# Ordering of the rotation-table slice and the residual seed in the attention loop of a raw-Bass cosformer plus top-2 MoE block

A Trainium2 kernel in raw Bass, reviewed for correctness before it was run.

## The reference

~~~python
import numpy as np
import jax
import jax.numpy as jnp
def _softmax(x, axis=-1):
    return jax.nn.softmax(x, axis=axis)
def _gelu(x):
    return jax.nn.gelu(x, approximate=True)
def _silu(x):
    return jax.nn.silu(x)
def _sigmoid(x):
    return jax.nn.sigmoid(x)
def _layernorm(x, axis=-1, eps=1e-05):
    m = jnp.mean(x, axis=axis, keepdims=True)
    v = jnp.var(x, axis=axis, keepdims=True)
    return (x - m) / jnp.sqrt(v + eps)
def _scatter_add(tgt, idx, src, axis=0):
    return tgt.at[idx].add(src)
def _segment_sum(src, seg, n):
    return jax.ops.segment_sum(src, seg, n)
kernel_name = 'mk_seq_preln_d1_jaxref_r8_a9350a'
def setup_inputs(seed: int=0):
    np.random.seed(seed)
    _w = jnp.asarray
    def _L0_attn_setup():
        import math
        import jax, jax.numpy as jnp
        import numpy as np
        NHEAD = 16
        HEAD_DIM = 64
        D_MODEL = 128
        B, T = (2, 512)
        def _cosformer(x, Wq, bq, Wk, bk, Wv, bv, Wo, bo):
            Bsz, Tlen, _ = x.shape
            H, dh = (NHEAD, HEAD_DIM)
            Q = (x @ Wq + bq).reshape(Bsz, Tlen, H, dh)
            K = (x @ Wk + bk).reshape(Bsz, Tlen, H, dh)
            V = (x @ Wv + bv).reshape(Bsz, Tlen, H, dh)
            Qp = jax.nn.relu(Q)
            Kp = jax.nn.relu(K)
            angles = math.pi / (2.0 * Tlen) * jnp.arange(Tlen, dtype=jnp.float32)
            cosw = jnp.cos(angles)[None, :, None, None]
            sinw = jnp.sin(angles)[None, :, None, None]
            Qc, Qs = (Qp * cosw, Qp * sinw)
            Kc, Ks = (Kp * cosw, Kp * sinw)
            tm = lambda a: jnp.moveaxis(a, 1, 0)
            Qc, Qs, Kc, Ks, Vt = (tm(Qc), tm(Qs), tm(Kc), tm(Ks), tm(V))
            S0 = jnp.zeros((Bsz, H, dh, dh), dtype=x.dtype)
            z0 = jnp.zeros((Bsz, H, dh), dtype=x.dtype)
            def step(carry, inp):
                S_cos, S_sin, z_cos, z_sin = carry
                qc, qs, kc, ks_, v = inp
                S_cos = S_cos + kc[..., :, None] * v[..., None, :]
                S_sin = S_sin + ks_[..., :, None] * v[..., None, :]
                z_cos = z_cos + kc
                z_sin = z_sin + ks_
                num = jnp.einsum('bhi,bhij->bhj', qc, S_cos) + jnp.einsum('bhi,bhij->bhj', qs, S_sin)
                den = jnp.sum(qc * z_cos + qs * z_sin, axis=-1)
                den = jnp.maximum(den, 1e-06)[..., None]
                return ((S_cos, S_sin, z_cos, z_sin), num / den)
            _, out = jax.lax.scan(step, (S0, S0, z0, z0), (Qc, Qs, Kc, Ks, Vt))
            out = jnp.moveaxis(out, 0, 1).reshape(Bsz, Tlen, H * dh)
            return out @ Wo + bo
        key = jax.random.key(seed)
        ks = jax.random.split(key, 9)
        HD = NHEAD * HEAD_DIM
        s_in = 1.0 / math.sqrt(D_MODEL)
        s_out = 1.0 / math.sqrt(HD)
        return {'x': jax.random.normal(ks[0], (B, T, D_MODEL), dtype=jnp.float32), 'Wq': jax.random.normal(ks[1], (D_MODEL, HD), dtype=jnp.float32) * s_in, 'bq': jnp.zeros((HD,), dtype=jnp.float32), 'Wk': jax.random.normal(ks[2], (D_MODEL, HD), dtype=jnp.float32) * s_in, 'bk': jnp.zeros((HD,), dtype=jnp.float32), 'Wv': jax.random.normal(ks[3], (D_MODEL, HD), dtype=jnp.float32) * s_in, 'bv': jnp.zeros((HD,), dtype=jnp.float32), 'Wo': jax.random.normal(ks[4], (HD, D_MODEL), dtype=jnp.float32) * s_out, 'bo': jnp.zeros((D_MODEL,), dtype=jnp.float32)}
    _L0_attn_in = _L0_attn_setup()
    def _L0_ffn_setup():
        import jax, jax.numpy as jnp
        import numpy as np
        B, S, D, E, F, TOP_K = (4, 256, 128, 8, 512, 2)
        key = jax.random.key(seed)
        k0, k1, k2, k3 = jax.random.split(key, 4)
        init = lambda k, shape, fan: (jax.random.normal(k, shape, jnp.float32) / np.sqrt(fan)).astype(jnp.float32)
        return {'x': jax.random.normal(k0, (B, S, D), jnp.float32), 'gate_w': init(k1, (D, E), D), 'w1': init(k2, (E, D, F), D), 'b1': jnp.zeros((E, F), jnp.float32), 'w2': init(k3, (E, F, D), F), 'b2': jnp.zeros((E, D), jnp.float32)}
    _L0_ffn_in = _L0_ffn_setup()
    _d = {'L0_attn_x': _L0_attn_in['x'], 'L0_attn_Wq': _L0_attn_in['Wq'], 'L0_attn_bq': _L0_attn_in['bq'], 'L0_attn_Wk': _L0_attn_in['Wk'], 'L0_attn_bk': _L0_attn_in['bk'], 'L0_attn_Wv': _L0_attn_in['Wv'], 'L0_attn_bv': _L0_attn_in['bv'], 'L0_attn_Wo': _L0_attn_in['Wo'], 'L0_attn_bo': _L0_attn_in['bo'], 'L0_ffn_gate_w': _L0_ffn_in['gate_w'], 'L0_ffn_w1': _L0_ffn_in['w1'], 'L0_ffn_b1': _L0_ffn_in['b1'], 'L0_ffn_w2': _L0_ffn_in['w2'], 'L0_ffn_b2': _L0_ffn_in['b2']}
    _x0 = _d['L0_attn_x']
    _d['L0_attn_x'] = jax.random.normal(jax.random.fold_in(jax.random.key(seed), 1), (1, 2048, 128), dtype=_x0.dtype)
    del _x0
    return _d
def reference(L0_attn_x, L0_attn_Wq, L0_attn_bq, L0_attn_Wk, L0_attn_bk, L0_attn_Wv, L0_attn_bv, L0_attn_Wo, L0_attn_bo, L0_ffn_gate_w, L0_ffn_w1, L0_ffn_b1, L0_ffn_w2, L0_ffn_b2):
    def _L0_attn_ref(x, Wq, bq, Wk, bk, Wv, bv, Wo, bo):
        import math
        import jax, jax.numpy as jnp
        import numpy as np
        NHEAD = 16
        HEAD_DIM = 64
        D_MODEL = 128
        B, T = (2, 512)
        def _cosformer(x, Wq, bq, Wk, bk, Wv, bv, Wo, bo):
            Bsz, Tlen, _ = x.shape
            H, dh = (NHEAD, HEAD_DIM)
            Q = (x @ Wq + bq).reshape(Bsz, Tlen, H, dh)
            K = (x @ Wk + bk).reshape(Bsz, Tlen, H, dh)
            V = (x @ Wv + bv).reshape(Bsz, Tlen, H, dh)
            Qp = jax.nn.relu(Q)
            Kp = jax.nn.relu(K)
            angles = math.pi / (2.0 * Tlen) * jnp.arange(Tlen, dtype=jnp.float32)
            cosw = jnp.cos(angles)[None, :, None, None]
            sinw = jnp.sin(angles)[None, :, None, None]
            Qc, Qs = (Qp * cosw, Qp * sinw)
            Kc, Ks = (Kp * cosw, Kp * sinw)
            tm = lambda a: jnp.moveaxis(a, 1, 0)
            Qc, Qs, Kc, Ks, Vt = (tm(Qc), tm(Qs), tm(Kc), tm(Ks), tm(V))
            S0 = jnp.zeros((Bsz, H, dh, dh), dtype=x.dtype)
            z0 = jnp.zeros((Bsz, H, dh), dtype=x.dtype)
            def step(carry, inp):
                S_cos, S_sin, z_cos, z_sin = carry
                qc, qs, kc, ks_, v = inp
                S_cos = S_cos + kc[..., :, None] * v[..., None, :]
                S_sin = S_sin + ks_[..., :, None] * v[..., None, :]
                z_cos = z_cos + kc
                z_sin = z_sin + ks_
                num = jnp.einsum('bhi,bhij->bhj', qc, S_cos) + jnp.einsum('bhi,bhij->bhj', qs, S_sin)
                den = jnp.sum(qc * z_cos + qs * z_sin, axis=-1)
                den = jnp.maximum(den, 1e-06)[..., None]
                return ((S_cos, S_sin, z_cos, z_sin), num / den)
            _, out = jax.lax.scan(step, (S0, S0, z0, z0), (Qc, Qs, Kc, Ks, Vt))
            out = jnp.moveaxis(out, 0, 1).reshape(Bsz, Tlen, H * dh)
            return out @ Wo + bo
        return _cosformer(x, Wq, bq, Wk, bk, Wv, bv, Wo, bo)
    def _L0_ffn_ref(x, gate_w, w1, b1, w2, b2):
        import jax, jax.numpy as jnp
        import numpy as np
        B, S, D, E, F, TOP_K = (4, 256, 128, 8, 512, 2)
        b, s, d = x.shape
        e = gate_w.shape[1]
        xf = x.reshape(-1, d)
        t = xf.shape[0]
        logits = xf @ gate_w
        top_w, top_idx = jax.lax.top_k(logits, TOP_K)
        top_w = jax.nn.softmax(top_w.astype(jnp.float32), axis=-1).astype(x.dtype)
        combine = jnp.zeros((t, e), x.dtype).at[jnp.arange(t)[:, None], top_idx].add(top_w)
        h = jax.nn.gelu(jnp.einsum('td,edf->tef', xf, w1) + b1, approximate=False)
        y = jnp.einsum('tef,efd->ted', h, w2) + b2
        out = jnp.einsum('ted,te->td', y, combine)
        return out.reshape(b, s, d)
    x = L0_attn_x
    x = x + _L0_attn_ref(_layernorm(x, axis=-1), L0_attn_Wq, L0_attn_bq, L0_attn_Wk, L0_attn_bk, L0_attn_Wv, L0_attn_bv, L0_attn_Wo, L0_attn_bo)
    x = x + _L0_ffn_ref(_layernorm(x, axis=-1), L0_ffn_gate_w, L0_ffn_w1, L0_ffn_b1, L0_ffn_w2, L0_ffn_b2)
    return x
_drawn_inputs = setup_inputs
def setup_inputs(seed=0):
    import zlib
    import numpy as np
    out = dict(_drawn_inputs(seed))
    spreads = {'L0_attn_bq': (0.0, 0.836),
     'L0_attn_bk': (0.0, 1.089),
     'L0_attn_bv': (0.0, 0.1),
     'L0_attn_bo': (0.0, 0.1),
     'L0_ffn_b1': (0.0, 0.1),
     'L0_ffn_b2': (0.0, 0.1)}
    factors = {}
    for name, (base, spread) in spreads.items():
        noise = np.random.default_rng([zlib.crc32(name.encode()), seed]).standard_normal(out[name].shape)
        drawn = base * np.exp(spread * noise) if base else spread * noise
        out[name] = jnp.asarray(drawn.astype(out[name].dtype))
    for name, factor in factors.items():
        out[name] = (out[name] * factor).astype(out[name].dtype)
    return out
~~~

## The kernel before

This version failed with a data race:

~~~text
RaceCondition: Single-core race (core 0)
READ(cs4) without proper synchronization with prior op WRITE(cs4) which is DVE instruction #45, but this READ is only synchronized with DVE instructions through #44.
Prior Instruction I-795 : DVE TensorCopy out=[dt.float32@cs4_set:[[8, 128], [1, 8]]] in=[dt.float32@rot_set:R[DVE_tmp_796][[32, 128], [16, 2], [1, 4]]] 
Current Instruction I-803 : DVE TensorCopy out=[dt.float32@vcs_set+64:[[8320, 128], [130, 16]]] in=[dt.float32@cs4_set:[[8, 128], [0, 16]]] 
~~~

~~~python
import math
from contextlib import ExitStack
import numpy as np
import concourse.bass as bass
from concourse import mybir
ALU = mybir.AluOpType
ACT = mybir.ActivationFunctionType
F32 = mybir.dt.float32
F32R = mybir.dt.float32r
U32 = mybir.dt.uint32
P = 128
T, D = 2048, 128
H, DH = 16, 64
HD = H * DH
E, F = 8, 512
EPS = 1e-5
DEN_MIN = 1e-6
NC = T // P
SC = 4
NS = NC // SC
ST = SC * P
NP = H // 2
VW = DH + 1
CS = 2 * VW
GH = 4
NG = H // GH
FB = F // P
EJ = 2
QK_JOBS = 2 * NP
KN_JOBS = 2 * SC
BIG_JOBS = QK_JOBS + KN_JOBS
V_JOBS = 2 * SC
GROUPS = SC * NG
STEPS = EJ * NS
def moe_block(nc, x, Wq, bq, Wk, bk, Wv, bv, Wo, bo, gate_w, w1, b1, w2, b2,
              c_rot, c_mask, c_ident, c_iota, out):
    with ExitStack() as ctx:
        def sb(name, shape, dt=F32):
            return ctx.enter_context(nc.sbuf_tensor(name, shape, dt))
        def sem(name):
            return ctx.enter_context(nc.semaphore(name))
        ps = ctx.enter_context(nc.psum_tensor("ps", [P, 8, 512], F32))
        x_sb = sb("x_sb", [P, NC, D])
        w_hi = [sb(f"w_hi{k}", [P, HD], F32R) for k in range(3)]
        w_lo = [sb(f"w_lo{k}", [P, HD], F32R) for k in range(3)]
        wo_sb = sb("wo_sb", [P, NP, D])
        gate_sb = sb("gate_sb", [P, E])
        gate_hi = sb("gate_hi", [P, E], F32R)
        gate_lo = sb("gate_lo", [P, E], F32R)
        brows = sb("brows", [2 * NP + E * FB, P])
        bcols = sb("bcols", [P, 2 * NP + E * FB])
        bv_all = sb("bv_all", [P, HD])
        bo_all = sb("bo_all", [P, D])
        b2_sb = sb("b2_sb", [E, D])
        rot = sb("rot", [P, 2, NC])
        mask = sb("mask", [P, P])
        ident = sb("ident", [P, P])
        iota = sb("iota", [P, E])
        neg_half = sb("neg_half", [P, NC])
        mv = sb("mv", [P, NC, 2])
        st6 = sb("st6", [P, NC, 6])
        rstd = sb("rstd", [P, NC])
        veps = sb("veps", [P, NC])
        xh = sb("xh", [P, SC, D])
        xT_hi = sb("xT_hi", [P, ST], F32R)
        xT_lo = sb("xT_lo", [P, ST], F32R)
        qT = sb("qT", [P, NP, ST])
        kT = sb("kT", [P, NP, ST])
        kn = sb("kn", [P, SC, HD])
        w_in = [kn[:, k, :] for k in range(3)]
        vb = sb("vb", [P, 2, HD // 2])
        vcs = sb("vcs", [P, SC, H, 2, VW])
        cs4 = sb("cs4", [P, 2, SC])
        am = sb("am", [P, 2, GH, P])
        state = sb("state", [P, NP, CS])
        tc = sb("tc", [P, 2, GH, VW])
        tcs = sb("tcs", [P, 2, H, VW])
        rden = sb("rden", [P, 2, H])
        dmax = sb("dmax", [P, 2, H])
        on = sb("on", [P, 2, H, DH])
        oT = sb("oT", [P, 2, NP, P])
        x2 = sb("x2", [P, SC, D])
        mv2 = sb("mv2", [P, SC, 2])
        st62 = sb("st62", [P, SC, 6])
        rstd2 = sb("rstd2", [P, SC])
        veps2 = sb("veps2", [P, SC])
        yh = sb("yh", [P, SC, D])
        yT_hi = sb("yT_hi", [P, ST], F32R)
        yT_lo = sb("yT_lo", [P, ST], F32R)
        yTall = sb("yTall", [P, 2, T], F32R)
        lg = sb("lg", [P, SC, E])
        top = sb("top", [P, SC, E])
        idx = sb("idx", [P, SC, E], U32)
        idxf = sb("idxf", [P, SC, 2])
        holder = sb("holder", [P, 1])
        gap = sb("gap", [P, SC])
        th = sb("th", [P, SC])
        wts = sb("wts", [P, 2, SC])
        hot = sb("hot", [P, SC, E])
        comb = sb("comb", [P, SC, E])
        comb_all = sb("comb_all", [P, NC, E])
        combT = sb("combT", [E, SC, P])
        w1_in = sb("w1_in", [P, EJ, F])
        w1_hi = w_hi[0][:].rearrange("p (j f) -> p j f", j=EJ)
        w1_lo = w_lo[0][:].rearrange("p (j f) -> p j f", j=EJ)
        b1_now = sb("b1_now", [P, EJ * FB])
        w2_sb = sb("w2_sb", [P, EJ, FB, D])
        hT = qT[:].rearrange("p (a b) t -> p a b t", a=2)
        acc = x_sb
        x_in = [sem(f"x_in{k}") for k in range(NS)]
        c_in = sem("c_in")
        wl_in = [sem(f"wl_in{k}") for k in range(3)]
        brow_in = sem("brow_in")
        memsets = sem("memsets")
        bT_ps = sem("bT_ps")
        bT_ok = sem("bT_ok")
        whi_ok = sem("whi_ok")
        wlo_ok = sem("wlo_ok")
        var1 = sem("var1")
        rstd1_ok = sem("rstd1_ok")
        dve_step = sem("dve_step")
        xh_ok = sem("xh_ok")
        xT_ps = sem("xT_ps")
        xThi_ok = sem("xThi_ok")
        xTlo_ok = sem("xTlo_ok")
        big_ps = sem("big_ps")
        big_ok = sem("big_ok")
        v_ps = sem("v_ps")
        v_add = sem("v_add")
        v_cos = sem("v_cos")
        v_sin = sem("v_sin")
        vone = sem("vone")
        sc_ps = sem("sc_ps")
        am_ok = sem("am_ok")
        o_ps = sem("o_ps")
        tc_ok = sem("tc_ok")
        tcs_ok = sem("tcs_ok")
        st_ok = sem("st_ok")
        rden_ok = sem("rden_ok")
        on_ok = sem("on_ok")
        oT_ps = sem("oT_ps")
        oT_ok = sem("oT_ok")
        wo_ps = sem("wo_ps")
        x2_ok = sem("x2_ok")
        var2 = sem("var2")
        rstd2_ok = sem("rstd2_ok")
        yh_ok = sem("yh_ok")
        yT_ps = sem("yT_ps")
        yThi_ok = sem("yThi_ok")
        yTlo_ok = sem("yTlo_ok")
        yT_all = sem("yT_all")
        lg_ps = sem("lg_ps")
        gap_ok = sem("gap_ok")
        th_ok = sem("th_ok")
        comb_ok = sem("comb_ok")
        cT_ps = sem("cT_ps")
        cT_ok = sem("cT_ok")
        b2_ps = sem("b2_ps")
        acc0_ok = sem("acc0_ok")
        w1_load = [sem(f"w1_load{j}") for j in range(EJ)]
        w2_load = [sem(f"w2_load{j}") for j in range(EJ)]
        w1hi_ok = sem("w1hi_ok")
        w1lo_ok = sem("w1lo_ok")
        b1_ok = sem("b1_ok")
        h_ps = sem("h_ps")
        h_ok = sem("h_ok")
        y_ps = sem("y_ps")
        y_ok = sem("y_ok")
        stored = sem("stored")
        block = ctx.enter_context(nc.Block())
        f32 = lambda ap: ap.bitcast(F32)
        @block.sync
        def _(sp):
            xv = x.rearrange("a (c p) d -> p (a c) d", p=P)
            sp.dma_start(x_sb[:, 0:SC, :], xv[:, 0:SC, :]).then_inc(x_in[0], 16)
            sp.dma_start(w_in[0], Wq).then_inc(wl_in[0], 16)
            sp.dma_start(w_in[1], Wk).then_inc(wl_in[1], 16)
            sp.dma_start(w_in[2], Wv).then_inc(wl_in[2], 16)
            for k in range(1, NS):
                sp.dma_start(x_sb[:, k * SC:(k + 1) * SC, :], xv[:, k * SC:(k + 1) * SC, :]).then_inc(x_in[k], 16)
            sp.dma_start(wo_sb[:], Wo.rearrange("(b p) n -> p b n", p=P)).then_inc(c_in, 16)
            with sp.Fori(0, E // EJ) as i:
                for j in range(EJ):
                    sp.wait_ge(w1hi_ok, i * EJ + j)
                    sp.wait_ge(w1lo_ok, i * EJ + j)
                    sp.dma_start(w1_in[:, j, :], w1[bass.ds(i * EJ + j, 1), :, :].rearrange("e d f -> d (e f)")
                                 ).then_inc(w1_load[j], 16)
                    sp.wait_ge(y_ok, i * STEPS + j * NS)
                    sp.dma_start(w2_sb[:, j, :, :], w2[bass.ds(i * EJ + j, 1), :, :].rearrange("e (b p) d -> p (e b) d", p=P)
                                 ).then_inc(w2_load[j], 16)
            ov = out.rearrange("a (c p) d -> p (a c) d", p=P)
            for k in range(NS):
                sp.wait_ge(y_ok, E * NS - NS + k + 1)
                sp.dma_start(ov[:, k * SC:(k + 1) * SC, :], acc[:, k * SC:(k + 1) * SC, :]).then_inc(stored, 16)
            sp.wait_ge(stored, 16 * NS)
        @block.gpsimd
        def _(pool):
            pool.memset(neg_half[:], -0.5).then_inc(memsets, 1)
            pool.memset(state[:], 0.0).then_inc(memsets, 1)
            pool.wait_ge(memsets, 2)
            for k in range(NS):
                pool.wait_ge(var1, k + 1)
                pool.tensor_tensor(rstd[:, k * SC:(k + 1) * SC], veps[:, k * SC:(k + 1) * SC],
                                   neg_half[:, 0:SC], ALU.pow).then_inc(rstd1_ok, 1)
            with pool.Fori(0, NS) as i:
                for c in range(SC):
                    pool.wait_ge(rden_ok, i * SC + c + 1)
                    if c >= 2:
                        pool.wait_ge(oT_ps, i * 2 * SC + 2 * (c - 1))
                    pool.tensor_tensor(on[:, c % 2, :, :], tcs[:, c % 2, :, 0:DH],
                                       rden[:, c % 2, :, None].broadcast_to([P, H, DH]), ALU.mult
                                       ).then_inc(on_ok, 1)
                pool.wait_ge(var2, i + 1)
                pool.tensor_tensor(rstd2[:], veps2[:], neg_half[:, 0:SC], ALU.pow).then_inc(rstd2_ok, 1)
                pool.wait_ge(yThi_ok, i + 1)
                pool.tensor_copy(yTall[:, 0, bass.ds(i * ST, ST)], f32(yT_hi[:])).then_inc(yT_all, 1)
                pool.wait_ge(yTlo_ok, i + 1)
                pool.tensor_copy(yTall[:, 1, bass.ds(i * ST, ST)], f32(yT_lo[:])).then_inc(yT_all, 1)
        @block.scalar
        def _(act):
            act.dma_start(brows[0:NP, :], bq.rearrange("(r p) -> r p", p=P)).then_inc(brow_in, 16)
            act.dma_start(brows[NP:2 * NP, :], bk.rearrange("(r p) -> r p", p=P)).then_inc(brow_in, 16)
            act.dma_start(brows[2 * NP:, :], b1.rearrange("e (b p) -> (e b) p", p=P)).then_inc(brow_in, 16)
            act.dma_start(ident[:], c_ident).then_inc(brow_in, 16)
            act.dma_start(rot[:], c_rot.rearrange("p (a c) -> p a c", a=2)).then_inc(c_in, 16)
            act.dma_start(mask[:], c_mask).then_inc(c_in, 16)
            act.dma_start(bv_all[:], bv.rearrange("(a n) -> a n", a=1).broadcast_to([P, HD])).then_inc(c_in, 16)
            act.dma_start(bo_all[:], bo.rearrange("(a n) -> a n", a=1).broadcast_to([P, D])).then_inc(c_in, 16)
            act.dma_start(gate_sb[:], gate_w).then_inc(c_in, 16)
            act.dma_start(b2_sb[:], b2).then_inc(c_in, 16)
            act.dma_start(iota[:], c_iota).then_inc(c_in, 16)
            for k in range(3):
                act.wait_ge(wl_in[k], 16)
                act.activation(w_hi[k][:], w_in[k], ACT.Copy).then_inc(whi_ok, 1)
            act.wait_ge(bT_ps, 1)
            act.activation(bcols[:], ps[:, 6, 0:2 * NP + E * FB], ACT.Copy).then_inc(bT_ok, 1)
            act.wait_ge(c_in, 16 * 8)
            act.activation(gate_hi[:], gate_sb[:], ACT.Copy).then_inc(whi_ok, 1)
            act.wait_ge(bT_ok, 1)
            with act.Fori(0, NS) as i:
                act.wait_ge(xT_ps, i + 1)
                act.activation(xT_hi[:], ps[:, 7, :], ACT.Copy).then_inc(xThi_ok, 1)
                for j in range(QK_JOBS):
                    act.wait_ge(big_ps, i * BIG_JOBS + j + 1)
                    dst = (kT if j < NP else qT)[:, j % NP, :]
                    col = (NP if j < NP else 0) + j % NP
                    act.activation(dst, ps[:, j % 4, :], ACT.Relu, bias=bcols[:, col:col + 1]).then_inc(big_ok, 1)
                for m in range(KN_JOBS):
                    act.wait_ge(big_ps, i * BIG_JOBS + QK_JOBS + m + 1)
                    act.activation(kn[:, m // 2, (m % 2) * 512:(m % 2) * 512 + 512], ps[:, (QK_JOBS + m) % 4, :],
                                   ACT.Copy).then_inc(big_ok, 1)
                    act.wait_ge(v_add, i * V_JOBS + m + 1)
                    act.activation(vcs[:, m // 2, (m % 2) * 8:(m % 2) * 8 + 8, 0, 0:DH],
                                   vb[:, m % 2, :].rearrange("p (h d) -> p h d", d=DH), ACT.Copy,
                                   scale=cs4[:, 0, m // 2:m // 2 + 1]).then_inc(v_cos, 1)
                def turn_out(c):
                    for half in range(2):
                        act.wait_ge(oT_ps, i * 2 * SC + 2 * c + half + 1)
                        act.activation(oT[:, c % 2, half * 4:half * 4 + 4, :],
                                       ps[:, 6 + half, :].rearrange("p (a b) -> p a b", b=P), ACT.Copy
                                       ).then_inc(oT_ok, 1)
                for n in range(GROUPS):
                    c, g = n // NG, n % NG
                    act.wait_ge(o_ps, i * GROUPS + n + 1)
                    if n >= 2:
                        act.wait_ge(tcs_ok, i * GROUPS + n - 1)
                    act.activation(tc[:, n % 2, :, :].rearrange("p (a b) v -> p a b v", a=2),
                                   ps[:, 2 + 2 * (n % 2):4 + 2 * (n % 2), 0:2 * CS]
                                   .rearrange("p a (b s v) -> p a b s v", b=2, s=2)[:, :, :, 0, :],
                                   ACT.Copy, scale=cs4[:, 0, c:c + 1]).then_inc(tc_ok, 1)
                    if g == 2 and c >= 1:
                        turn_out(c - 1)
                turn_out(SC - 1)
                act.wait_ge(yT_ps, i + 1)
                act.activation(yT_hi[:], ps[:, 6, :], ACT.Copy).then_inc(yThi_ok, 1)
                act.wait_ge(gap_ok, i + 1)
                act.activation(th[:], gap[:], ACT.Tanh, scale=0.5).then_inc(th_ok, 1)
                act.wait_ge(cT_ps, i + 1)
                act.activation(combT[:], ps[0:E, 7, :].rearrange("p (a b) -> p a b", b=P), ACT.Copy).then_inc(cT_ok, 1)
            with act.Fori(0, E // EJ) as i:
                act.activation(b1_now[:], bcols[:, bass.ds(i * EJ * FB + 2 * NP, EJ * FB)], ACT.Copy).then_inc(b1_ok, 1)
                act.wait_ge(b1_ok, i + 1)
                for j in range(EJ):
                    act.wait_ge(w1_load[j], i * 16 + 16)
                    act.activation(w1_hi[:, j, :], w1_in[:, j, :], ACT.Copy).then_inc(w1hi_ok, 1)
                for n in range(STEPS):
                    j = n // NS
                    if n >= 2:
                        act.wait_ge(y_ps, i * STEPS + n - 1)
                    for b in range(FB):
                        act.wait_ge(h_ps, (i * STEPS + n) * FB + b + 1)
                        bank = (n * FB + b) % 4
                        act.activation(hT[:, n % 2, b, :], ps[:, bank, :], ACT.Gelu,
                                       bias=b1_now[:, j * FB + b:j * FB + b + 1]).then_inc(h_ok, 1)
        @block.vector
        def _(dve):
            steps = [0]
            def link(ins):
                steps[0] += 1
                ins.then_inc(dve_step, 1)
                dve.wait_ge(dve_step, steps[0])
            for k in range(NS):
                dve.wait_ge(x_in[k], 16)
                for c in range(k * SC, (k + 1) * SC):
                    last = dve.bn_stats(st6[:, c, :], x_sb[:, c, :])
                link(last)
                for c in range(k * SC, (k + 1) * SC):
                    last = dve.bn_aggr(mv[:, c, :], st6[:, c, :])
                link(last)
                dve.tensor_scalar(veps[:, k * SC:(k + 1) * SC], mv[:, k * SC:(k + 1) * SC, 1], EPS, None, ALU.add
                                  ).then_inc(var1, 1)
                if k < 3:
                    dve.wait_ge(whi_ok, k + 1)
                    dve.tensor_tensor(w_lo[k][:], w_in[k], f32(w_hi[k][:]), ALU.subtract).then_inc(wlo_ok, 1)
            dve.wait_ge(whi_ok, 4)
            dve.tensor_tensor(gate_lo[:], gate_sb[:], f32(gate_hi[:]), ALU.subtract).then_inc(wlo_ok, 1)
            dve.wait_ge(rstd1_ok, NS)
            dve.wait_ge(memsets, 2)
            base = steps[0]
            per = 0
            with dve.Fori(0, NS) as i:
                inner = [0]
                PER = 11
                def chain(ins):
                    inner[0] += 1
                    ins.then_inc(dve_step, 1)
                    dve.wait_ge(dve_step, i * PER + base + inner[0])
                for c in range(SC):
                    dve.tensor_scalar(xh[:, c, :], x_sb[:, bass.ds(i * SC + c, 1), :].rearrange("p a d -> p (a d)"),
                                      mv[:, bass.ds(i * SC + c, 1), 0], rstd[:, bass.ds(i * SC + c, 1)],
                                      ALU.subtract, ALU.mult).then_inc(xh_ok, 1)
                dve.tensor_copy(cs4[:], rot[:, :, bass.ds(i * SC, SC)])
                dve.wait_ge(xT_ps, i + 1)
                dve.wait_ge(xThi_ok, i + 1)
                dve.tensor_tensor(xT_lo[:], ps[:, 7, :], f32(xT_hi[:]), ALU.subtract).then_inc(xTlo_ok, 1)
                for c in range(SC):
                    for s in range(2):
                        last = dve.tensor_copy(vcs[:, c, :, s, DH], cs4[:, s, c:c + 1].broadcast_to([P, H]))
                last.then_inc(vone, 1)
                for m in range(V_JOBS):
                    dve.wait_ge(v_ps, i * V_JOBS + m + 1)
                    if m >= 2:
                        dve.wait_ge(v_cos, i * V_JOBS + m - 1)
                        dve.wait_ge(v_sin, i * V_JOBS + m - 1)
                    dve.tensor_tensor(vb[:, m % 2, :], ps[:, 4 + m % 2, :], bv_all[:, (m % 2) * 512:(m % 2) * 512 + 512],
                                      ALU.add).then_inc(v_add, 1)
                    dve.wait_ge(v_add, i * V_JOBS + m + 1)
                    dve.tensor_scalar(vcs[:, m // 2, (m % 2) * 8:(m % 2) * 8 + 8, 1, 0:DH],
                                      vb[:, m % 2, :].rearrange("p (h d) -> p h d", d=DH),
                                      cs4[:, 1, m // 2:m // 2 + 1], None, ALU.mult).then_inc(v_sin, 1)
                def masked(n):
                    dve.wait_ge(sc_ps, i * GROUPS + n + 1)
                    if n >= 2:
                        dve.wait_ge(o_ps, i * GROUPS + n - 1)
                    dve.tensor_tensor(am[:, n % 2, :, :], ps[:, n % 2, :].rearrange("p (a b) -> p a b", b=P),
                                      mask[:, None, :].broadcast_to([P, GH, P]), ALU.mult).then_inc(am_ok, 1)
                def taken(n):
                    c, g = n // NG, n % NG
                    ob = ps[:, 2 + 2 * (n % 2):4 + 2 * (n % 2), :]
                    dve.wait_ge(o_ps, i * GROUPS + n + 1)
                    dve.tensor_tensor(state[:, 2 * g:2 * g + 2, :], ob[:, :, 2 * CS:3 * CS],
                                      state[:, 2 * g:2 * g + 2, :], ALU.add).then_inc(st_ok, 1)
                    if g == 0 and c >= 2:
                        dve.wait_ge(on_ok, i * SC + c - 1)
                    dve.wait_ge(tc_ok, i * GROUPS + n + 1)
                    for q in range(2):
                        last = dve.scalar_tensor_tensor(
                            out=tcs[:, c % 2, g * GH + 2 * q:g * GH + 2 * q + 2, :],
                            in0=ob[:, q, 0:2 * CS].rearrange("p (b s v) -> p b s v", b=2, s=2)[:, :, 1, :],
                            scalar=cs4[:, 1, c:c + 1], in1=tc[:, n % 2, 2 * q:2 * q + 2, :],
                            op0=ALU.mult, op1=ALU.add)
                    last.then_inc(tcs_ok, 1)
                    if g == NG - 1:
                        dve.wait_ge(tcs_ok, i * GROUPS + n + 1)
                        chain(dve.tensor_scalar(dmax[:, c % 2, :], tcs[:, c % 2, :, DH], DEN_MIN, None, ALU.max))
                        dve.reciprocal(rden[:, c % 2, :], dmax[:, c % 2, :]).then_inc(rden_ok, 1)
                def residual(c):
                    dve.wait_ge(wo_ps, i * SC + c + 1)
                    dve.tensor_tensor(x2[:, c, :], ps[:, 7, 0:D], x2[:, c, :], ALU.add).then_inc(x2_ok, 1)
                dve.tensor_tensor(x2[:], x_sb[:, bass.ds(i * SC, SC), :],
                                  bo_all[:, None, :].broadcast_to([P, SC, D]), ALU.add)
                for n in range(GROUPS + 1):
                    if n < GROUPS:
                        masked(n)
                    if n >= 1:
                        taken(n - 1)
                    if n % NG == 3 and n >= NG:
                        residual(n // NG - 1)
                residual(SC - 1)
                dve.wait_ge(x2_ok, i * SC + SC)
                for c in range(SC):
                    last = dve.bn_stats(st62[:, c, :], x2[:, c, :])
                chain(last)
                dve.memset(holder[:], 0.0)
                for c in range(SC):
                    last = dve.bn_aggr(mv2[:, c, :], st62[:, c, :])
                chain(last)
                dve.tensor_scalar(veps2[:], mv2[:, :, 1], EPS, None, ALU.add).then_inc(var2, 1)
                dve.wait_ge(rstd2_ok, i + 1)
                for c in range(SC):
                    last = dve.tensor_scalar(yh[:, c, :], x2[:, c, :], mv2[:, c, 0:1], rstd2[:, c:c + 1],
                                             ALU.subtract, ALU.mult)
                last.then_inc(yh_ok, 1)
                dve.wait_ge(yT_ps, i + 1)
                dve.wait_ge(yThi_ok, i + 1)
                dve.tensor_tensor(yT_lo[:], ps[:, 6, :], f32(yT_hi[:]), ALU.subtract).then_inc(yTlo_ok, 1)
                dve.wait_ge(lg_ps, i + 1)
                chain(dve.tensor_copy(lg[:], ps[:, 7, 0:SC * E].rearrange("p (c e) -> p c e", e=E)))
                dve.memset(holder[:], 0.0)
                for c in range(SC):
                    last = dve.max(top[:, c, :], lg[:, c, :])
                chain(last)
                dve.tensor_tensor(gap[:], top[:, :, 0], top[:, :, 1], ALU.subtract).then_inc(gap_ok, 1)
                for c in range(SC):
                    last = dve.max_index(idx[:, c, :], top[:, c, :], lg[:, c, :])
                chain(last)
                dve.tensor_copy(idxf[:], idx[:, :, 0:2])
                dve.wait_ge(th_ok, i + 1)
                dve.tensor_scalar(wts[:, 0, :], th[:], 0.5, 0.5, ALU.mult, ALU.add)
                chain(dve.tensor_scalar(wts[:, 1, :], th[:], -0.5, 0.5, ALU.mult, ALU.add))
                for c in range(SC):
                    last = dve.tensor_scalar(hot[:, c, :], iota[:], idxf[:, c, 1:2], wts[:, 1, c:c + 1],
                                             ALU.is_equal, ALU.mult)
                    last = dve.tensor_scalar(comb[:, c, :], iota[:], idxf[:, c, 0:1], wts[:, 0, c:c + 1],
                                             ALU.is_equal, ALU.mult)
                chain(last)
                dve.tensor_tensor(comb[:], comb[:], hot[:], ALU.add).then_inc(comb_ok, 1)
                dve.wait_ge(comb_ok, i + 1)
                dve.tensor_copy(comb_all[:, bass.ds(i * SC, SC), :], comb[:])
                dve.wait_ge(b2_ps, i + 1)
                dve.tensor_tensor(acc[:, bass.ds(i * SC, SC), :], ps[:, 6, :].rearrange("p (c d) -> p c d", d=D),
                                  x2[:], ALU.add).then_inc(acc0_ok, 1)
                assert inner[0] == PER, inner[0]
            dve.wait_ge(acc0_ok, NS)
            with dve.Fori(0, E // EJ) as i:
                for j in range(EJ):
                    dve.wait_ge(w1hi_ok, i * EJ + j + 1)
                    dve.tensor_tensor(w1_lo[:, j, :], w1_in[:, j, :], f32(w1_hi[:, j, :]), ALU.subtract
                                      ).then_inc(w1lo_ok, 1)
                for n in range(STEPS):
                    j, s = n // NS, n % NS
                    dve.wait_ge(y_ps, i * STEPS + n + 1)
                    for c in range(SC):
                        k = s * SC + c
                        last = dve.scalar_tensor_tensor(
                            out=acc[:, k, :], in0=ps[:, 6 + n % 2, c * D:(c + 1) * D],
                            scalar=comb_all[:, k, bass.ds(i * EJ + j, 1)], in1=acc[:, k, :],
                            op0=ALU.mult, op1=ALU.add)
                    last.then_inc(y_ok, 1)
        @block.tensor
        def _(pe):
            mm = pe.matmul
            pe.wait_ge(brow_in, 16 * 4)
            pe.transpose(ps[:, 6, 0:2 * NP + E * FB], brows[:], ident[0:2 * NP + E * FB, 0:2 * NP + E * FB]
                         ).then_inc(bT_ps, 1)
            pe.wait_ge(bT_ok, 1)
            pe.wait_ge(c_in, 16 * 8)
            def split3(o, a, b, part_a, part_b):
                mm(o, part_a(a[0]), part_b(b[0]), start=True, stop=False)
                mm(o, part_a(a[0]), part_b(b[1]), start=False, stop=False)
                return mm(o, part_a(a[1]), part_b(b[0]), start=False, stop=True)
            with pe.Fori(0, NS) as i:
                for c in range(SC):
                    pe.wait_ge(xh_ok, i * SC + c + 1)
                    last = pe.transpose(ps[:, 7, c * P:(c + 1) * P], xh[:, c, :], ident[:])
                last.then_inc(xT_ps, 1)
                pe.wait_ge(xThi_ok, i + 1)
                pe.wait_ge(xTlo_ok, i + 1)
                for j in range(QK_JOBS):
                    w = 1 if j < NP else 0
                    if j == 0:
                        pe.wait_ge(whi_ok, 4)
                        pe.wait_ge(wlo_ok, 4)
                    if j >= 4:
                        pe.wait_ge(big_ok, i * BIG_JOBS + j - 3)
                    b = j % NP
                    split3(ps[:, j % 4, :], (w_hi[w], w_lo[w]), (xT_hi, xT_lo),
                           lambda t: t[:, b * P:(b + 1) * P], lambda t: t[:]).then_inc(big_ps, 1)
                for m in range(V_JOBS):
                    c, half = m // 2, m % 2
                    if m >= 2:
                        pe.wait_ge(v_add, i * V_JOBS + m - 1)
                    split3(ps[:, 4 + m % 2, :], (xT_hi, xT_lo), (w_hi[2], w_lo[2]),
                           lambda t: t[:, c * P:(c + 1) * P], lambda t: t[:, half * 512:half * 512 + 512]
                           ).then_inc(v_ps, 1)
                    j = QK_JOBS + m
                    pe.wait_ge(big_ok, i * BIG_JOBS + j - 3)
                    for q in range(4):
                        last = pe.transpose(ps[:, j % 4, q * P:(q + 1) * P],
                                            kT[:, half * 4 + q, c * P:(c + 1) * P], ident[:])
                    last.then_inc(big_ps, 1)
                pe.wait_ge(big_ok, i * BIG_JOBS + BIG_JOBS)
                pe.wait_ge(v_add, i * V_JOBS + V_JOBS)
                def scores(n):
                    c, g = n // NG, n % NG
                    if n >= 2:
                        pe.wait_ge(am_ok, i * GROUPS + n - 1)
                    for h in range(g * GH, (g + 1) * GH):
                        r = slice(64 * (h % 2), 64 * (h % 2) + 64)
                        last = mm(ps[:, n % 2, (h % GH) * P:(h % GH + 1) * P], kT[r, h // 2, c * P:(c + 1) * P],
                                  qT[r, h // 2, c * P:(c + 1) * P], start=True, stop=True)
                    last.then_inc(sc_ps, 1)
                def outputs(n):
                    c, g = n // NG, n % NG
                    pe.wait_ge(am_ok, i * GROUPS + n + 1)
                    if n >= 2:
                        pe.wait_ge(tcs_ok, i * GROUPS + n - 1)
                        pe.wait_ge(st_ok, i * GROUPS + n - 1)
                    if c >= 1:
                        pe.wait_ge(st_ok, i * GROUPS + n - NG + 1)
                    if g == 0:
                        pe.wait_ge(v_cos, i * V_JOBS + 2 * c + 2)
                        pe.wait_ge(v_sin, i * V_JOBS + 2 * c + 2)
                        pe.wait_ge(vone, i + 1)
                    for h in range(g * GH, (g + 1) * GH):
                        r = slice(64 * (h % 2), 64 * (h % 2) + 64)
                        o = ps[:, 2 + 2 * (n % 2) + (h % GH) // 2, (h % 2) * CS:(h % 2 + 1) * CS]
                        mm(o, am[:, n % 2, h % GH, :], vcs[:, c, h, :, :].rearrange("p s v -> p (s v)"),
                           start=True, stop=False)
                        mm(o, qT[r, h // 2, c * P:(c + 1) * P], state[r, h // 2, :], start=False, stop=True)
                    for h in range(g * GH, (g + 1) * GH):
                        r = slice(64 * (h % 2), 64 * (h % 2) + 64)
                        o = ps[r, 2 + 2 * (n % 2) + (h % GH) // 2, 2 * CS:3 * CS]
                        last = mm(o, kn[:, c, h * DH:(h + 1) * DH], vcs[:, c, h, :, :].rearrange("p s v -> p (s v)"),
                                  start=True, stop=True)
                    last.then_inc(o_ps, 1)
                def turn_out(c):
                    pe.wait_ge(on_ok, i * SC + c + 1)
                    for half in range(2):
                        if half == 1 and c >= 1:
                            pe.wait_ge(x2_ok, i * SC + c)
                        for q in range(4):
                            pr = half * 4 + q
                            last = pe.transpose(ps[:, 6 + half, q * P:(q + 1) * P],
                                                on[:, c % 2, 2 * pr:2 * pr + 2, :].rearrange("p h d -> p (h d)"),
                                                ident[:])
                        last.then_inc(oT_ps, 1)
                def project(c):
                    pe.wait_ge(oT_ok, i * 2 * SC + 2 * c + 2)
                    for pr in range(NP):
                        last = mm(ps[:, 7, 0:D], oT[:, c % 2, pr, :], wo_sb[:, pr, :], start=(pr == 0), stop=(pr == NP - 1))
                    last.then_inc(wo_ps, 1)
                for n in range(GROUPS + 1):
                    if n < GROUPS:
                        scores(n)
                    if n >= 1:
                        outputs(n - 1)
                    if n % NG == 2 and n >= NG:
                        turn_out(n // NG - 1)
                    if n % NG == 3 and n >= NG:
                        project(n // NG - 1)
                turn_out(SC - 1)
                project(SC - 1)
                pe.wait_ge(yh_ok, i + 1)
                for c in range(SC):
                    last = pe.transpose(ps[:, 6, c * P:(c + 1) * P], yh[:, c, :], ident[:])
                last.then_inc(yT_ps, 1)
                pe.wait_ge(yThi_ok, i + 1)
                pe.wait_ge(yTlo_ok, i + 1)
                for c in range(SC):
                    last = split3(ps[:, 7, c * E:(c + 1) * E], (yT_hi, yT_lo), (gate_hi, gate_lo),
                                  lambda t: t[:, c * P:(c + 1) * P], lambda t: t[:])
                last.then_inc(lg_ps, 1)
                pe.wait_ge(comb_ok, i + 1)
                for c in range(SC):
                    last = pe.transpose(ps[0:E, 7, c * P:(c + 1) * P], comb[:, c, :], ident[:])
                last.then_inc(cT_ps, 1)
                pe.wait_ge(cT_ok, i + 1)
                for c in range(SC):
                    last = mm(ps[:, 6, c * D:(c + 1) * D], combT[:, c, :], b2_sb[:], start=True, stop=True)
                last.then_inc(b2_ps, 1)
            pe.wait_ge(acc0_ok, NS)
            pe.wait_ge(yT_all, 2 * NS)
            with pe.Fori(0, E // EJ) as i:
                def hidden(n):
                    j, s = n // NS, n % NS
                    if s == 0:
                        pe.wait_ge(w1lo_ok, i * EJ + j + 1)
                        pe.wait_ge(w1hi_ok, i * EJ + j + 1)
                    for b in range(FB):
                        k = n * FB + b
                        if k >= 4:
                            pe.wait_ge(h_ok, i * STEPS * FB + k - 3)
                        split3(ps[:, k % 4, :], (w1_hi, w1_lo), (0, 1),
                               lambda t: t[:, j, b * P:(b + 1) * P], lambda t: yTall[:, t, s * ST:(s + 1) * ST]
                               ).then_inc(h_ps, 1)
                def down(n):
                    j = n // NS
                    pe.wait_ge(h_ok, (i * STEPS + n + 1) * FB)
                    if n % NS == 0:
                        pe.wait_ge(w2_load[j], i * 16 + 16)
                    if n >= 2:
                        pe.wait_ge(y_ok, i * STEPS + n - 1)
                    for c in range(SC):
                        for b in range(FB):
                            last = mm(ps[:, 6 + n % 2, c * D:(c + 1) * D], hT[:, n % 2, b, c * P:(c + 1) * P],
                                      w2_sb[:, j, b, :], start=(b == 0), stop=(b == FB - 1))
                    last.then_inc(y_ps, 1)
                for n in range(STEPS + 1):
                    if n < STEPS:
                        hidden(n)
                    if n >= 1:
                        down(n - 1)
                pe.wait_ge(y_ok, i * STEPS + STEPS)
_INS = ["L0_attn_x", "L0_attn_Wq", "L0_attn_bq", "L0_attn_Wk", "L0_attn_bk", "L0_attn_Wv", "L0_attn_bv",
        "L0_attn_Wo", "L0_attn_bo", "L0_ffn_gate_w", "L0_ffn_w1", "L0_ffn_b1", "L0_ffn_w2", "L0_ffn_b2"]
def shape_constants():
    angles = np.float32(math.pi / (2.0 * T)) * np.arange(T, dtype=np.float32)
    rot = np.stack([np.cos(angles), np.sin(angles)]).astype(np.float32)
    rot = np.ascontiguousarray(rot.reshape(2, NC, P).transpose(2, 0, 1).reshape(P, 2 * NC))
    mask = np.triu(np.ones((P, P), np.float32))
    iota = np.tile(np.arange(E, dtype=np.float32), (P, 1))
    return {"c_rot": rot, "c_mask": mask, "c_ident": np.eye(P, dtype=np.float32), "c_iota": iota}
def kernel(**inputs):
    import concourse.bacc as bacc
    from concourse.bass_utils import run_bass_kernel_spmd
    nc = bacc.Bacc("TRN2", target_bir_lowering=False, num_devices=1)
    arrays = {f"in_{name}": np.ascontiguousarray(inputs[name]) for name in _INS}
    arrays.update(shape_constants())
    args = [nc.dram_tensor(n, a.shape, mybir.dt.from_np(a.dtype), kind="ExternalInput").ap()
            for n, a in arrays.items()]
    out = nc.dram_tensor("out", (1, T, D), F32, kind="ExternalOutput").ap()
    moe_block(nc, *args, out)
    r = run_bass_kernel_spmd(nc, [arrays], core_ids=[0])
    return r.results[0]["out"]
~~~

## The change

The kernel runs pre-norm cosformer attention over 2048 tokens in four trips of four 128-token chunks, then a dense eight-expert top-2 FFN, with hand-written semaphores on five engines. This revision gives the per-trip copy of the cos/sin columns into `cs4` its own semaphore, `cs_ok`, which both the vector engine and the scalar engine wait on before reading `cs4`. It also puts the residual seed `x2 = x + bo` on the vector engine's self-ordering chain and raises the per-trip chain length from 11 to 12 to match.

~~~diff
--- before.py
+++ after.py
@@ -128,8 +128,9 @@
         v_ps = sem("v_ps")
         v_add = sem("v_add")
         v_cos = sem("v_cos")
         v_sin = sem("v_sin")
+        cs_ok = sem("cs_ok")
         vone = sem("vone")
         sc_ps = sem("sc_ps")
         am_ok = sem("am_ok")
         o_ps = sem("o_ps")
@@ -249,8 +250,10 @@
                     act.wait_ge(big_ps, i * BIG_JOBS + QK_JOBS + m + 1)
                     act.activation(kn[:, m // 2, (m % 2) * 512:(m % 2) * 512 + 512], ps[:, (QK_JOBS + m) % 4, :],
                                    ACT.Copy).then_inc(big_ok, 1)
                     act.wait_ge(v_add, i * V_JOBS + m + 1)
+                    if m == 0:
+                        act.wait_ge(cs_ok, i + 1)
                     act.activation(vcs[:, m // 2, (m % 2) * 8:(m % 2) * 8 + 8, 0, 0:DH],
                                    vb[:, m % 2, :].rearrange("p (h d) -> p h d", d=DH), ACT.Copy,
                                    scale=cs4[:, 0, m // 2:m // 2 + 1]).then_inc(v_cos, 1)
                 def turn_out(c):
@@ -319,21 +322,22 @@
             base = steps[0]
             per = 0
             with dve.Fori(0, NS) as i:
                 inner = [0]
-                PER = 11
+                PER = 12
                 def chain(ins):
                     inner[0] += 1
                     ins.then_inc(dve_step, 1)
                     dve.wait_ge(dve_step, i * PER + base + inner[0])
                 for c in range(SC):
                     dve.tensor_scalar(xh[:, c, :], x_sb[:, bass.ds(i * SC + c, 1), :].rearrange("p a d -> p (a d)"),
                                       mv[:, bass.ds(i * SC + c, 1), 0], rstd[:, bass.ds(i * SC + c, 1)],
                                       ALU.subtract, ALU.mult).then_inc(xh_ok, 1)
-                dve.tensor_copy(cs4[:], rot[:, :, bass.ds(i * SC, SC)])
+                dve.tensor_copy(cs4[:], rot[:, :, bass.ds(i * SC, SC)]).then_inc(cs_ok, 1)
                 dve.wait_ge(xT_ps, i + 1)
                 dve.wait_ge(xThi_ok, i + 1)
                 dve.tensor_tensor(xT_lo[:], ps[:, 7, :], f32(xT_hi[:]), ALU.subtract).then_inc(xTlo_ok, 1)
+                dve.wait_ge(cs_ok, i + 1)
                 for c in range(SC):
                     for s in range(2):
                         last = dve.tensor_copy(vcs[:, c, :, s, DH], cs4[:, s, c:c + 1].broadcast_to([P, H]))
                 last.then_inc(vone, 1)
@@ -376,10 +380,10 @@
                         dve.reciprocal(rden[:, c % 2, :], dmax[:, c % 2, :]).then_inc(rden_ok, 1)
                 def residual(c):
                     dve.wait_ge(wo_ps, i * SC + c + 1)
                     dve.tensor_tensor(x2[:, c, :], ps[:, 7, 0:D], x2[:, c, :], ALU.add).then_inc(x2_ok, 1)
-                dve.tensor_tensor(x2[:], x_sb[:, bass.ds(i * SC, SC), :],
-                                  bo_all[:, None, :].broadcast_to([P, SC, D]), ALU.add)
+                chain(dve.tensor_tensor(x2[:], x_sb[:, bass.ds(i * SC, SC), :],
+                                        bo_all[:, None, :].broadcast_to([P, SC, D]), ALU.add))
                 for n in range(GROUPS + 1):
                     if n < GROUPS:
                         masked(n)
                     if n >= 1:
~~~

## The check

The check is the build for the chip, then a run in the instruction-level simulator with its race detector on. The run must end, and the outputs must be finite and agree with the reference within bounds. The ways it can end:

A. it passes
B. a data race: two accesses to the same memory (SBUF, PSUM or DRAM) that nothing orders, a PSUM bank conflict among them
C. a semaphore race: a wait that different increments can meet, or an increment or clear that is not ordered with a wait and can change what the wait sees
D. deadlock or hang: instructions wait on each other for ever, whether the build finds the cycle, the simulator stops, or the run times out
E. NaN or inf turns up in an output or on the way
F. wrong values: finite, but they differ from the reference by more than the check allows
G. a read of memory that was never written or still holds another tile's data, or an access out of bounds
H. the build refuses the kernel: no space, an operand or instruction that the hardware rules do not allow, or a check of the builder such as low-precision accumulation
I. the chip stops the program with an error

## The review, before the run

**The reported race.** `cs4` is written once per trip by `dve.tensor_copy(cs4[:], ...).then_inc(cs_ok, 1)`. DVE waits `cs_ok >= i + 1` before the `vcs[..., DH]` copies, so the self-read is ordered. ACT waits the same value at `m == 0` before its first read. Rewriting `cs4` next trip is safe against ACT's reads: DVE has waited `tc_ok` for all 16 groups, and on ACT these follow every `v_cos`.

**Chain count.** `base` is 8 (two links × NS). One trip makes 1 (x2) + 4 (dmax) + bn_stats, bn_aggr, lg, max, max_index, wts and comb, which is 12. `PER = 12` and the assert agree. `cs_ok` rises once per trip.

**Other DVE reads of its own writes.**
- `vb`: the `v_add` self-wait.
- `state`: `st_ok`, then PE `outputs` (`n-NG+1`), then `o_ps`, back to DVE.
- `tcs` to `dmax`: `tcs_ok`. `dmax` to `rden`: chain.
- `x2`: the new chain before `residual`, then `x2_ok`.
- `idxf` and `wts[0]`: both precede the chained `wts[1]`.
- `comb` to `comb_all`: `comb_ok`.
- FFN `acc[:, k]`: last written four steps earlier. `down(n)` waits `y_ok` for step n-2, and each trip ends on `y_ok >= i*STEPS+STEPS`.

**Cross-engine reuse.**
- `yT_hi`/`yT_lo` are read by Pool. The next write follows `rstd2_ok`, which Pool raises after both copies.
- `tcs`, `rden` and `on`: `on_ok >= i*SC+c-1` and `oT_ps >= 2(c-1)` match their two slots.
- Aliases hold: `kn` staging is protected by `wlo_ok`, then PE, then `big_ps`. `w1_hi`/`w1_lo` over `w_hi[0]`/`w_lo[0]` follow the last QK job. `hT` over `qT` follows the last `o_ps`.
- `hT` slots 0 and 1 at a new FFN trip are safe, because `h_ps` follows the PE's end-of-trip `y_ok` wait.

**PSUM.** Banks 0–3 rotate on `big_ok`, `am_ok` and `h_ok`; 2–5 on `tcs_ok` and `st_ok`; 6 and 7 on `oT_ok`, `x2_ok` and `y_ok`. No PE write meets an unordered reader. A bank holds 3×130 = 390 columns. Accumulation groups in a bank open and close one at a time, so clearing written-bits is harmless.

**Deadlock.** PE runs scores(n) then outputs(n-1); DVE runs masked(n) then taken(n-1). `project(0)` at step 7 needs ACT's `turn_out(0)`, which follows tc(6), and outputs(6) was issued just before. The waits that stand directly before SP's load of `w1_in[1]` are for the previous expert's hi and lo parts. The w2 load at `y_ok >= 4` stalls but proceeds.

**Semaphore sums.** `c_in` gets eight DMAs and is waited at 128. `brow_in` gets four, waited at 64. `w1_load`/`w2_load` never have two DMAs in flight on one semaphore.

**Values.** The mask is key ≤ query, state excludes the current chunk, and angles use T = 2048. The tanh form equals the two-way softmax, and b2 enters through `combT`. Every `vcs` element is written before use. Hi/lo splits protect the routing logits.

**Doubtful places.**
- `taken` adds `state` after `o_ps` but before `tc_ok`, while ACT's `tc` activation reads the same two banks. Nothing orders the two reads. The Trainium skill's PSUM page says ACT and DVE reads on one bank and quadrant collide on silicon. This place deserves the least trust.
- `b1_now` is rewritten by ACT at each FFN trip while the Gelus of n=7 of the previous trip are ordered only by ACT's program order. This is write-after-read on one in-order engine, unlike the read-after-write reported before.
- `scores` sends matmuls from row halves 0–63 and 64–127 into one bank. The Trainium skill's PSUM page leaves that to software; the simulator is unlikely to model it.

The build already passed before this change, which adds only one semaphore, a few waits and increments.

Chances: A 0.60, B 0.27, C 0.01, D 0.03, E 0.01, F 0.05, G 0.01, H 0.01, I 0.01

Forecast: A

## The result

The version failed with a data race.

~~~text
PsumBankConflict: PSUM bank conflict (core 0): PE WRITE(ps) and the earlier PE WRITE(ps) both use PSUM bank 0, partitions 0-31, and nothing orders them: the earlier instruction is PE instruction #110 and engine PE is only synchronized with PE instructions through #109. PSUM collision: two Tensor Engine matmuls from different row tiles (stationary operands at SBUF partitions 0 and 64, tiling mode 64x128) write the same PSUM bank quadrant (partitions 0-127 and 0-127) without ordering. The PE array runs different row tiles of one tiling mode concurrently; on trn2 this is NRT error 1004 (PSUM_COLLISION) at 4 or more fp32 columns per matmul and silently wrong sums at 1-2 columns. Order the two with a semaphore wait, or put them on different banks. (neuron-cc's scheduler fences such pairs, in a pass concourse does not run; Tile serializes the accesses to each PSUM bank.)
Prior Instruction I-1645 :  PE Matmult wait:S[v_add]>=R[PE_tmp_1642] out=[dt.float32@ps_set:[[4096, 128], [1, 128]]] in=[dt.float32@qT_set:[[4096, 64], [1, 128]], dt.float32@kT_set:[[4096, 64], [1, 128]]] start_tensor_calc=True stop_tensor_calc=True tile_size=(64, 128) tile_position=(0, 0) 
Current Instruction I-1646 :  PE Matmult out=[dt.float32@ps_set+128:[[4096, 128], [1, 128]]] in=[dt.float32@qT_set+262144:[[4096, 64], [1, 128]], dt.float32@kT_set+262144:[[4096, 64], [1, 128]]] start_tensor_calc=True stop_tensor_calc=True tile_size=(64, 128) tile_position=(64, 0) 
~~~

## The repair

A later version passed the same check. Against the failing version:

~~~diff
--- before.py
+++ after.py
@@ -53,7 +53,7 @@
         bo_all = sb("bo_all", [P, D])
         b2_sb = sb("b2_sb", [E, D])
         rot = sb("rot", [P, 2, NC])
-        mask = sb("mask", [P, P])
+        mask = sb("mask", [P, 2 * P])
         ident = sb("ident", [P, P])
         iota = sb("iota", [P, E])
         neg_half = sb("neg_half", [P, NC])
@@ -71,9 +71,9 @@
         vb = sb("vb", [P, 2, HD // 2])
         vcs = sb("vcs", [P, SC, H, 2, VW])
         cs4 = sb("cs4", [P, 2, SC])
-        am = sb("am", [P, 2, GH, P])
+        am = sb("am", [P, 2, 2, 2 * P])
         state = sb("state", [P, NP, CS])
-        tc = sb("tc", [P, 2, GH, VW])
+        tc = sb("tc", [P, 2, 2, GH // 2, VW])
         tcs = sb("tcs", [P, 2, H, VW])
         rden = sb("rden", [P, 2, H])
         dmax = sb("dmax", [P, 2, H])
@@ -267,7 +267,7 @@
                     act.wait_ge(o_ps, i * GROUPS + n + 1)
                     if n >= 2:
                         act.wait_ge(tcs_ok, i * GROUPS + n - 1)
-                    act.activation(tc[:, n % 2, :, :].rearrange("p (a b) v -> p a b v", a=2),
+                    act.activation(tc[:, n % 2, :, :, :],
                                    ps[:, 2 + 2 * (n % 2):4 + 2 * (n % 2), 0:2 * CS]
                                    .rearrange("p a (b s v) -> p a b s v", b=2, s=2)[:, :, :, 0, :],
                                    ACT.Copy, scale=cs4[:, 0, c:c + 1]).then_inc(tc_ok, 1)
@@ -295,6 +295,7 @@
                         bank = (n * FB + b) % 4
                         act.activation(hT[:, n % 2, b, :], ps[:, bank, :], ACT.Gelu,
                                        bias=b1_now[:, j * FB + b:j * FB + b + 1]).then_inc(h_ok, 1)
+                act.wait_ge(h_ok, i * STEPS * FB + STEPS * FB)
         @block.vector
         def _(dve):
             steps = [0]
@@ -356,22 +357,21 @@
                     dve.wait_ge(sc_ps, i * GROUPS + n + 1)
                     if n >= 2:
                         dve.wait_ge(o_ps, i * GROUPS + n - 1)
-                    dve.tensor_tensor(am[:, n % 2, :, :], ps[:, n % 2, :].rearrange("p (a b) -> p a b", b=P),
-                                      mask[:, None, :].broadcast_to([P, GH, P]), ALU.mult).then_inc(am_ok, 1)
+                    dve.tensor_tensor(am[:, n % 2, :, :], ps[:, 0:2, 0:2 * P],
+                                      mask[:, None, :].broadcast_to([P, 2, 2 * P]), ALU.mult).then_inc(am_ok, 1)
                 def taken(n):
                     c, g = n // NG, n % NG
                     ob = ps[:, 2 + 2 * (n % 2):4 + 2 * (n % 2), :]
-                    dve.wait_ge(o_ps, i * GROUPS + n + 1)
-                    dve.tensor_tensor(state[:, 2 * g:2 * g + 2, :], ob[:, :, 2 * CS:3 * CS],
-                                      state[:, 2 * g:2 * g + 2, :], ALU.add).then_inc(st_ok, 1)
                     if g == 0 and c >= 2:
                         dve.wait_ge(on_ok, i * SC + c - 1)
                     dve.wait_ge(tc_ok, i * GROUPS + n + 1)
-                    for q in range(2):
+                    dve.tensor_tensor(state[:, 2 * g:2 * g + 2, :], ob[:, :, 2 * CS:3 * CS],
+                                      state[:, 2 * g:2 * g + 2, :], ALU.add).then_inc(st_ok, 1)
+                    for r in range(2):
                         last = dve.scalar_tensor_tensor(
-                            out=tcs[:, c % 2, g * GH + 2 * q:g * GH + 2 * q + 2, :],
-                            in0=ob[:, q, 0:2 * CS].rearrange("p (b s v) -> p b s v", b=2, s=2)[:, :, 1, :],
-                            scalar=cs4[:, 1, c:c + 1], in1=tc[:, n % 2, 2 * q:2 * q + 2, :],
+                            out=tcs[:, c % 2, g * GH + r:(g + 1) * GH:2, :],
+                            in0=ob[:, r, 0:2 * CS].rearrange("p (b s v) -> p b s v", b=2, s=2)[:, :, 1, :],
+                            scalar=cs4[:, 1, c:c + 1], in1=tc[:, n % 2, r, :, :],
                             op0=ALU.mult, op1=ALU.add)
                     last.then_inc(tcs_ok, 1)
                     if g == NG - 1:
@@ -497,11 +497,12 @@
                 pe.wait_ge(v_add, i * V_JOBS + V_JOBS)
                 def scores(n):
                     c, g = n // NG, n % NG
-                    if n >= 2:
-                        pe.wait_ge(am_ok, i * GROUPS + n - 1)
+                    if n >= 1:
+                        pe.wait_ge(am_ok, i * GROUPS + n)
                     for h in range(g * GH, (g + 1) * GH):
                         r = slice(64 * (h % 2), 64 * (h % 2) + 64)
-                        last = mm(ps[:, n % 2, (h % GH) * P:(h % GH + 1) * P], kT[r, h // 2, c * P:(c + 1) * P],
+                        col = (h % GH) // 2 * P
+                        last = mm(ps[:, h % 2, col:col + P], kT[r, h // 2, c * P:(c + 1) * P],
                                   qT[r, h // 2, c * P:(c + 1) * P], start=True, stop=True)
                     last.then_inc(sc_ps, 1)
                 def outputs(n):
@@ -517,16 +518,20 @@
                         pe.wait_ge(v_sin, i * V_JOBS + 2 * c + 2)
                         pe.wait_ge(vone, i + 1)
                     for h in range(g * GH, (g + 1) * GH):
-                        r = slice(64 * (h % 2), 64 * (h % 2) + 64)
-                        o = ps[:, 2 + 2 * (n % 2) + (h % GH) // 2, (h % 2) * CS:(h % 2 + 1) * CS]
-                        mm(o, am[:, n % 2, h % GH, :], vcs[:, c, h, :, :].rearrange("p s v -> p (s v)"),
-                           start=True, stop=False)
-                        mm(o, qT[r, h // 2, c * P:(c + 1) * P], state[r, h // 2, :], start=False, stop=True)
+                        q, r = h % GH // 2, h % 2
+                        mm(ps[:, 2 + 2 * (n % 2) + r, q * CS:(q + 1) * CS], am[:, n % 2, r, q * P:(q + 1) * P],
+                           vcs[:, c, h, :, :].rearrange("p s v -> p (s v)"), start=(q == 0), stop=False,
+                           skip_group_check=True)
                     for h in range(g * GH, (g + 1) * GH):
-                        r = slice(64 * (h % 2), 64 * (h % 2) + 64)
-                        o = ps[r, 2 + 2 * (n % 2) + (h % GH) // 2, 2 * CS:3 * CS]
-                        last = mm(o, kn[:, c, h * DH:(h + 1) * DH], vcs[:, c, h, :, :].rearrange("p s v -> p (s v)"),
-                                  start=True, stop=True)
+                        q, r = h % GH // 2, h % 2
+                        rows = slice(64 * r, 64 * r + 64)
+                        mm(ps[:, 2 + 2 * (n % 2) + r, q * CS:(q + 1) * CS], qT[rows, h // 2, c * P:(c + 1) * P],
+                           state[rows, h // 2, :], start=False, stop=True, skip_group_check=True)
+                    for h in range(g * GH, (g + 1) * GH):
+                        q, r = h % GH // 2, h % 2
+                        last = mm(ps[64 * r:64 * r + 64, 2 + 2 * (n % 2) + q, 2 * CS:3 * CS],
+                                  kn[:, c, h * DH:(h + 1) * DH], vcs[:, c, h, :, :].rearrange("p s v -> p (s v)"),
+                                  start=True, stop=True, skip_group_check=True)
                     last.then_inc(o_ps, 1)
                 def turn_out(c):
                     pe.wait_ge(on_ok, i * SC + c + 1)
@@ -612,7 +617,7 @@
     angles = np.float32(math.pi / (2.0 * T)) * np.arange(T, dtype=np.float32)
     rot = np.stack([np.cos(angles), np.sin(angles)]).astype(np.float32)
     rot = np.ascontiguousarray(rot.reshape(2, NC, P).transpose(2, 0, 1).reshape(P, 2 * NC))
-    mask = np.triu(np.ones((P, P), np.float32))
+    mask = np.tile(np.triu(np.ones((P, P), np.float32)), (1, 2))
     iota = np.tile(np.arange(E, dtype=np.float32), (P, 1))
     return {"c_rot": rot, "c_mask": mask, "c_ident": np.eye(P, dtype=np.float32), "c_iota": iota}
 def kernel(**inputs):
~~~

## Which parts matter

Each of these was run through the same check:

- only the part of the repair at lines 56 to 56 (from `mask = sb("mask", [P, P])`) of the failing version: was refused by the build ("AssertionError: in_.size() = 16384, out.size() = 32768 in_.shape = (128, 128), out.shape = (128, 256) /   line 627, in kernel: moe_block(nc, *args, out) /   line 220, in moe_block: @block.scalar")
- only the part of the repair at lines 74 to 270 (from `am = sb("am", [P, 2, GH, P])`) of the failing version: was refused by the build ("AssertionError: scalar_tensor_tensor free size mismatch: AP[0] has 130 elements per partition, AP[2] has 260 elements per partition /   line 627, in kernel: moe_block(nc, *args, out) /   line 298, in moe_block: @block.vector")
- only the part of the repair at lines 298 to 360 (from `@block.vector`) of the failing version: was refused by the build ("AssertionError: Failed to broadcast [[128, 128], [1, 1], [1, 128]] to [128, 2, 256] /   line 628, in kernel: moe_block(nc, *args, out) /   line 299, in moe_block: @block.vector")
- only the part of the repair at lines 370 to 504 (from `for q in range(2):`) of the failing version: was refused by the build ("IndexError: too many indices for AP: access pattern is 4-dimensional, but 5 were indexed /   line 630, in kernel: moe_block(nc, *args, out) /   line 298, in moe_block: @block.vector")
- only the part of the repair at lines 520 to 615 (from `r = slice(64 * (h % 2), 64 * (h % 2) + 64)`) of the failing version: was refused by the build ("AssertionError: in_.size() = 32768, out.size() = 16384 in_.shape = (128, 256), out.shape = (128, 128) /   line 631, in kernel: moe_block(nc, *args, out) /   line 220, in moe_block: @block.scalar")
- the repair without its part at lines 56 to 56 (from `mask = sb("mask", [P, P])`) of the failing version: was refused by the build ("AssertionError: in_.size() = 32768, out.size() = 16384 in_.shape = (128, 256), out.shape = (128, 128) /   line 632, in kernel: moe_block(nc, *args, out) /   line 220, in moe_block: @block.scalar")

## Why

**The fault.** It lies in `scores(n)`, which the change does not touch. The loop over `h` sets `r = slice(64 * (h % 2), 64 * (h % 2) + 64)`. Even heads therefore use stationary rows 0–63 and odd heads rows 64–127, which are two row tiles of the 64x128 tiling mode. All four matmuls of a group write `ps[:, n % 2, (h % GH) * P:(h % GH + 1) * P]`: disjoint columns, but one bank and all 128 partitions. The loop has no wait inside it, so nothing orders a head after its neighbour.

**How the message fits.** PE issues 1 bias transpose. In the first trip it then issues 4 `xh` transposes, 16×3 = 48 Q/K matmuls, and 8×(3+4) = 56 V matmuls and `kT` transposes. That makes 109. Counting only matmuls and transposes, from one, #110 is the matmul of `n = 0`, `h = 0` in the first trip.

The waits for all `big_ok` and `v_add` increments, just before the scores, explain "only synchronized with PE instructions through #109". The current instruction is `h = 1`. Its output is at element 128 of bank 0. Its operands start at 262144 = 64×4096 elements, which is partition 64.

**Why it appeared only now.** Just before the first `scores`, PE waits for `v_add` to reach 8. DVE raises `v_add` only after the `vcs[:, c, :, s, DH]` copies. The earlier run stopped at such a copy's read of `cs4`, so PE could not have reached this code. The `cs_ok` waits let this run go past those copies. The row-tile fault was already in the earlier version.

**What the repair does.** The score output becomes `ps[:, h % 2, col:col + P]`. Rows 0–63 write only bank 0 and rows 64–127 only bank 1. This cures the conflict, because different row tiles no longer share a bank.

- A group now occupies both banks, so `scores` waits for the previous group's mask: `pe.wait_ge(am_ok, i * GROUPS + n)` from `n >= 1`.
- The wider `mask`, the new `am` shape and the new read in `masked` follow the new layout.

In `outputs`, the failing version also sent heads of both row tiles to one bank, with a full-array `am` matmul between them. The repair gives each parity its own bank. It also runs all `am` matmuls first, with `start=(q == 0)`. A second `start=True` in that bank would clear the first head's written-bits before its `state` matmul accumulates. The `tc` shape and the stride-2 write to `tcs` follow from this. No run shows whether the old `outputs` would have been reported.

**Unrelated to the message.** The final `act.wait_ge(h_ok, ...)` orders the next rewrite of `b1_now` after the Gelu reads. Moving `tc_ok` ahead of the `state` add keeps DVE and ACT from reading the same banks together. No run shows whether the check needs either.

**What the part runs decide.** All five isolated parts, and the repair without the `mask` line, were refused by the build over shapes, broadcasting or indexing. They show only that the layout pieces depend on one another. A smaller candidate would be the score-bank change with its mask, `am` and wait changes, and `outputs` changed only to index the new `am`. It is not run, and it would leave heads of both row tiles writing one bank in `outputs`.

## On a chip

It would do harm: the Trainium skill's PSUM page reports that two TensorE writes from different row tiles of one tiling mode into one bank and quadrant raise `PSUM_COLLISION` (status 1004) at four or more fp32 columns per matmul. Each matmul here writes 128 columns, and the tool message says the same.

## The review in hindsight

The review found the place, listed it as doubtful and discounted it: "`scores` sends matmuls from row halves 0–63 and 64–127 into one bank. The Trainium skill's PSUM page leaves that to software; the simulator is unlikely to model it." The last clause was assumed. The check's own wording for case B includes "a PSUM bank conflict among them", which made a known same-bank hazard a likely report.

The PSUM paragraph said "No PE write meets an unordered reader." It tested PE writes against readers and did not test whether one PE write is ordered after another. In the code, `h % 2` alternates the row tile, `n % 2` keeps the bank fixed across the four heads, and no wait stands between them. That settles the hazard before any run.

The least trust went instead to the ACT and DVE reads in `taken`. The repair reorders those reads too, but they are not what stopped this run. The review also did not ask how far the earlier run could have got. PE needed eight `v_add` increments that DVE issues after the failing copies, so nothing in `scores` had yet been checked.

The checks of `cs_ok` and of `PER = 12` were right, but 0.27 on B was low for a hazard the review had itself named.

## What to carry to other kernels

When matmuls contract over fewer than 128 rows and their operands start at different partitions, list row tile, tiling mode, bank and quadrants for each, and check that no two row tiles of one tiling mode write one bank and quadrant without a wait on the completion of the earlier write or an explicit drain between them. Disjoint columns and program order on PE do not help. After a fix to the first reported race, review all code that the earlier run could not have reached as if it had never been checked.
